# A change to a kernel

A Trainium2 kernel in raw Bass. Each change is traced through the code before it is run; then its result is given, and at the end why.

## The inputs

The reference program's inputs, by name, type and shape:

~~~text
x: float32 [1, 128, 256]
ctx_1024: float32 [1, 12544, 256]
fside_Bx16xSxS2_0: float32 [1, 16, 128, 12544]
mask_BxS2_bf1: bool [1, 12544]
L0_xattn_W_q: float32 [256, 256]
L0_xattn_W_k: float32 [256, 256]
L0_xattn_W_v: float32 [256, 256]
L0_attn_source_embedding: float32 [512, 256]
L0_attn_value_embedding: float32 [512, 256]
L0_attn_Wq: float32 [256, 1024]
L0_attn_bq: float32 [1024]
L0_attn_Wk: float32 [256, 1024]
L0_attn_bk: float32 [1024]
L0_attn_Wv: float32 [256, 1024]
L0_attn_bv: float32 [1024]
L0_attn_Wo: float32 [1024, 256]
L0_attn_bo: float32 [256]
L0_attn_ln_g: float32 [256]
L0_attn_ln_b: float32 [256]
L0_ffn_Wr: float32 [256, 8]
L0_ffn_Wg: float32 [8, 256, 512]
L0_ffn_Wu: float32 [8, 256, 512]
L0_ffn_Wd: float32 [8, 512, 256]
L0_ffn_Sg: float32 [256, 512]
L0_ffn_Su: float32 [256, 512]
L0_ffn_Sd: float32 [512, 256]
L1_xattn_Wq: float32 [256, 256]
L1_xattn_bq: float32 [256]
L1_xattn_Wk: float32 [256, 256]
L1_xattn_bk: float32 [256]
L1_xattn_Wv: float32 [256, 256]
L1_xattn_bv: float32 [256]
L1_xattn_Wo: float32 [256, 256]
L1_xattn_bo: float32 [256]
L1_attn_Win: float32 [256, 256]
L1_attn_bin_: float32 [256]
L1_attn_A_log: float32 [256, 64]
L1_attn_B: float32 [256, 64]
L1_attn_C: float32 [256, 64]
L1_attn_Dp: float32 [256]
L1_attn_dt: float32 [256]
L1_attn_Wout: float32 [256, 256]
L1_attn_bout: float32 [256]
L1_ffn_Wg: float32 [256, 8]
L1_ffn_bg: float32 [8]
L1_ffn_We: float32 [8, 256, 256]
L1_ffn_be: float32 [8, 256]
L2_xattn_Wq: float32 [256, 1024]
L2_xattn_Wk: float32 [256, 1024]
L2_xattn_Wv: float32 [256, 1024]
L2_xattn_Wo: float32 [1024, 256]
L2_attn_Wq: float32 [256, 16, 64]
L2_attn_Wkv_down: float32 [256, 64]
L2_attn_Wk_up: float32 [64, 16, 64]
L2_attn_Wv_up: float32 [64, 16, 64]
L2_attn_Wout: float32 [16, 64, 256]
L2_ffn_router_w: float32 [256, 16]
L2_ffn_router_b: float32 [16]
L2_ffn_w1: float32 [16, 256, 512]
L2_ffn_b1: float32 [16, 512]
L2_ffn_w2: float32 [16, 512, 256]
L2_ffn_b2: float32 [16, 256]
L3_xattn_Wq: float32 [256, 256]
L3_xattn_bq: float32 [256]
L3_xattn_Wk: float32 [256, 256]
L3_xattn_bk: float32 [256]
L3_xattn_Wv: float32 [256, 256]
L3_xattn_bv: float32 [256]
L3_xattn_Wo: float32 [256, 256]
L3_xattn_bo: float32 [256]
L3_attn_Wq: float32 [256, 256]
L3_attn_bq: float32 [256]
L3_attn_Wk: float32 [256, 256]
L3_attn_bk: float32 [256]
L3_attn_Wv: float32 [256, 256]
L3_attn_bv: float32 [256]
L3_attn_Wo: float32 [256, 256]
L3_attn_bo: float32 [256]
L3_ffn_Ws1: float32 [256, 1024]
L3_ffn_bs1: float32 [1024]
L3_ffn_Ws2: float32 [512, 256]
L3_ffn_bs2: float32 [256]
L3_ffn_We1: float32 [12, 256, 1536]
L3_ffn_be1: float32 [12, 1536]
L3_ffn_We2: float32 [12, 768, 256]
L3_ffn_be2: float32 [12, 256]
L3_ffn_Wr: float32 [256, 12]
L3_ffn_br: float32 [12]
~~~

## The kernel

This version passes the check below. Parts that the changes do not touch are left out, as marked.

~~~python
from contextlib import ExitStack, contextmanager
import numpy as np
import concourse.bass as bass
from concourse import mybir
F32 = mybir.dt.float32
BF16 = mybir.dt.bfloat16
U8 = mybir.dt.uint8
I32 = mybir.dt.int32
ALU = mybir.AluOpType
ACT = mybir.ActivationFunctionType
AX = mybir.AxisListType.X
P = 128
# ... lines 13 to 17 left out
GRP = 14
GC = CH // GRP
GW = GC * P
# ... lines 21 to 33 left out
    def sb(self, name, shape, dt=F32):
        return self.ctx.enter_context(self.nc.sbuf_tensor(f"{self.name}_{name}", list(shape), dt))
    def ps(self, name, shape, dt=F32):
# ... lines 37 to 44 left out
        ph = Phase(nc, ctx, name)
# ... lines 46 to 57 left out
def token_norm(nc, ph, com, xnT_ps, busy=18):
    stats, mv, rstd = ph.sb("stats", [P, 6]), ph.sb("mv", [P, 2]), ph.sb("rstd", [P, 1])
    norm_step, root_ready, xn_ready, xnT_in_psum, xnT_ready = (
        ph.sem(s) for s in ("norm_step", "root_ready", "xn_ready", "xnT_in_psum", "xnT_ready"))
# ... lines 62 to 86 left out
TURNS = 4
# ... lines 88 to 92 left out
        self.com, self.at = com, at
# ... lines 94 to 247 left out
class StateKernel:
    PER = 6
    def __init__(self, nc, ph, com, a):
        self.nc, self.com, self.a = nc, com, a
# ... lines 252 to 254 left out
        S = ph.sem
# ... lines 256 to 276 left out
    def scalar_front(self, act):
        act.wait_ge(self.loaded, 64)
        self.nc.scalar.activation(self.a_log[:, :, :], self.a_log[:, :, :], ACT.Exp, bias=0.0,
                                  scale=-1.0).then_inc(self.decay_ready, 1)
# ... lines 281 to 293 left out
    def scalar_step(self, act, g, i):
        act.wait_ge(self.k_step, g * self.n + i + 1)
        self.nc.scalar.activation(self.powers[i][:, :], self.steps[:, :], ACT.Exp, bias=0.0,
                                  scale=self.rate[:, i % KT, bass.ds(g * self.PER + i // KT, 1)]
# ... lines 298 to 326 left out
def prepare_context(nc, com, a, scr, stores):
    with phase(nc, "prep") as ph:
# ... lines 329 to 345 left out
        turn = ph.ps("turn", [P, TURNS, 512])
        work = ph.ps("work", [P, 2, 2, 512])
        norm_vector, norm_scalar, norm_tensor = token_norm(
            nc, ph, com, turn[:, 0, 0:D].rearrange("p (k n) -> p k n", k=KT), busy=0)
        S = ph.sem
# ... lines 351 to 379 left out
        def steps_at(e, g, i):
            if isinstance(g, int) and g < LATE:
                return []
            return [n for n in STEPS_AT[e].get(i, ()) if not isinstance(g, int) or n < LAST_STEPS]
        def done(e, g):
            if isinstance(g, int) and g <= LATE:
                return n_by[e] + g * n_short[e]
            return (g + 1) * n_by[e] - LATE * (n_by[e] - n_short[e])
        def filled(g):
            if isinstance(g, int) and g <= LATE:
# ... lines 390 to 397 left out
        def is_last(g):
            return isinstance(g, int) and g == GRP - 1
# ... lines 400 to 403 left out
        with nc.Block() as block:
# ... lines 405 to 475 left out
            def _(pe):
                norm_tensor(pe)
                def turn_weights(n):
                    for k in range(KT):
                        for o in range(KT):
                            last = nc.tensor.transpose(turn[:, bank_of[n], (k * KT + o) * P:(k * KT + o + 1) * P],
# ... lines 482 to 504 left out
                def turn_group(g):
                    pe.wait_ge(ctx_loaded, g * 16 + 16)
                    for t in range(TURNS):
                        pe.wait_ge(turn_copied["vs"[t % 2]], g * 2 + t // 2 + 1)
                        for j, (c, k) in enumerate(turns[4 * t:4 * t + 4]):
                            last = nc.tensor.transpose(turn[:, t, j * P:(j + 1) * P],
                                                       ctx_nat[:, c, k * P:(k + 1) * P], com.ident[:, :])
                        last.then_inc(turn_in_psum, 1)
                def group(g, plan):
                    for i, (what, j, _e) in enumerate(plan):
# ... lines 515 to 519 left out
                        elif isinstance(g, int) and 0 < g <= LATE:
                            b = len(short) + i - 2
                            e, before = short[b][2], done(short[b][2], g - 1) + rank(b)
                        elif isinstance(g, int) and g == 0:
# ... lines 524 to 530 left out
                        if what in ("s0", "k1", "k3"):
                            if isinstance(g, int) and g == 0 and what == "s0":
# ... lines 533 to 541 left out
                        elif what == "v2":
                            if isinstance(g, int) and g == 0:
# ... lines 544 to 558 left out
            def take_turned(eng, copy, g, ts, plan):
                last_block = plan[-1][1]
                for t in ts:
# ... lines 562 to 564 left out
                    if not (isinstance(g, int) and g == 0):
                        eng.wait_ge(work_full, filled(g) - (0 if last_block // 2 == t else 1))
                    n = 2 if t < 3 else 1
                    copy(ctxT[:, :, 2 * t * P:(2 * t + n) * P].rearrange("p k (c q) -> p c k q", q=P),
                         turn[:, t, 0:n * 2 * P].rearrange("p (c k q) -> p c k q", k=KT, q=P)
# ... lines 570 to 588 left out
            def _(dve):
                norm_vector(dve)
                def take_weights(n_i, n):
                    dve.wait_ge(wT_in_psum, n_i + 1)
                    if n in ("k1", "k3"):
                        for k in range(KT):
                            last = nc.vector.tensor_copy(wT[n][:, k, :].rearrange("p (e h) -> p h e", h=HEADS),
                                                         turn[:, bank_of[n], k * D:(k + 1) * D]
# ... lines 597 to 599 left out
                    nc.vector.tensor_copy(wT[n][:, :, :].rearrange("p k n -> p (k n)"),
                                          turn[:, bank_of[n], :]).then_inc(wT_ready, 1)
# ... lines 602 to 612 left out
                def group(g, plan):
# ... lines 614 to 620 left out
                    for i, (what, j, e) in enumerate(plan):
# ... lines 622 to 632 left out
                        if what == "s0":
                            nc.vector.tensor_reduce(com.mx0[:, bass.ds(g, 1)], w, mybir.AxisListType.XY, ALU.max)
# ... lines 635 to 637 left out
                        if isinstance(g, int) and g == 0 and nk == 0:
# ... lines 639 to 643 left out
                        else:
                            ins = nc.vector.scalar_tensor_tensor(
                                out=out, in0=w, scalar=bk["k3"][:, j:j + 1],
                                in1=mask[:, :].rearrange("p (b s) -> p b s", b=2), op0=ALU.add, op1=ALU.mult)
                        ins.then_inc(freed["v"], 1)
                        nk += 1
                        if isinstance(g, int) and g == LATE - 1 and i == FRONT_AT["v"]:
                            states.vector_front(dve)
                take_turned(dve, nc.vector.tensor_copy, 0, (0, 2), plan)
                each_group(dve, group)
                states.vector_end(dve)
            @block.scalar
            def _(act):
                norm_scalar(act)
                act.wait_ge(qfT_ready, 1)
                def group(g, plan):
                    nk = 0
                    for i, (what, j, e) in enumerate(plan):
                        if i == len(plan) - 1 and not is_last(g):
                            take_turned(act, nc.scalar.copy, g + 1, (1, 3), plan)
                        if e == "s":
                            take_values(act, nc.scalar.copy, g, what, j, i).then_inc(freed["s"], 1)
                            if isinstance(g, int) and g == LATE - 1 and i == FRONT_AT["s"]:
                                states.scalar_front(act)
                            if not isinstance(g, int) and i == 10:
                                act.wait_ge(states.rate_ready, KT)
                                act.wait_ge(states.steps_step, 3)
                            for step in steps_at("s", g, i):
                                states.scalar_step(act, g - LATE, step)
                        elif what in ("k1", "k3"):
                            parts = kparts[nk % 2]
                            act.wait_ge(parts_stored[nk % 2], (g * 2 + nk // 2 + 1) * 16 * N_COPIES)
                            act.wait_ge(freed["v"], done("v", g) + rank(i))
                            nc.scalar.copy(parts[:, 0, :], kf[nk % 2][:, :]).then_inc(hi_ready, 1)
                            act.wait_ge(rest_ready, g * 4 + nk + 1)
                            nc.scalar.copy(parts[:, 1, :], kf[nk % 2][:, :]).then_inc(mid_ready, 1)
                            nk += 1
                take_turned(act, nc.scalar.copy, 0, (1, 3), plan)
                each_group(act, group)
            @block.gpsimd
            def _(pool):
                nc.gpsimd.memset(ones_tile[:, :], 1.0).then_inc(ones_ready, 1)
                nc.gpsimd.memset(vst["v3"][:, :, :, 16:17], 1.0).then_inc(ones_set, 1)
                nc.gpsimd.memset(fill_value[:, :], high_parts(1e8)[2]).then_inc(ones_set, 1)
                for row in (2, 1):
                    pool.wait_ge(ones_set, 4 - row)
                    nc.gpsimd.affine_select(out=fill_value[:, :], in_=fill_value[:, :], compare_op=ALU.is_ge,
                                            fill=high_parts(1e8)[row - 1], base=-row, pattern=[[0, 1]],
                                            channel_multiplier=1).then_inc(ones_set, 1)
                states.on_pool(pool)
                with pool.Fori(0, GRP) as g:
                    for nk in range(4):
                        k, parts = kf[nk % 2], kparts[nk % 2]
                        pool.wait_ge(hi_ready, g * 4 + nk + 1)
                        nc.gpsimd.tensor_tensor(k[:, :], k[:, :], parts[:, 0, :], ALU.subtract).then_inc(rest_ready, 1)
                        pool.wait_ge(mid_ready, g * 4 + nk + 1)
                        nc.gpsimd.tensor_tensor(parts[:, 2, :], k[:, :], parts[:, 1, :],
                                                ALU.subtract).then_inc(parts_ready, 1)
def common(nc, ctx):
    class Shared:
        pass
    com, scr = Shared(), Shared()
    def sb(name, shape, dt=F32):
        return ctx.enter_context(nc.sbuf_tensor("all_" + name, shape, dt))
    com.x, com.xn, com.xnT = sb("x", [P, D]), sb("xn", [P, D]), sb("xnT", [P, KT, P])
    com.ident, com.identb = sb("ident", [P, P]), sb("identb", [P, P], BF16)
    com.root = sb("root", [P, 1])
    com.S, com.mx0 = sb("S", [P, SK]), sb("mx0", [P, GRP])
    com.k_rev = sb("k_rev", [P, KT, P])
    scr.ctxT = nc.dram_tensor("scratch_ctxT", [P, KT, SK], F32).ap()
    scr.fill = nc.dram_tensor("scratch_fill", [1, 6, SK], BF16).ap()
    scr.kstack = {n: nc.dram_tensor("scratch_" + n, [len(p), D, SK], BF16).ap() for n, p in PIECES.items()}
    scr.att1 = nc.dram_tensor("scratch_att1", [HEADS, P, 16], F32).ap()
    scr.v = {n: nc.dram_tensor("scratch_" + n, [HEADS, P, CH, w], F32).ap()
             for n, w in (("v1", 16), ("v2", 64), ("v3", 17))}
    return com, scr
R = 7
LAG = 3
def head_stream(nc, ph, com, heads, vw, att, v_src, q=None, k_half=None, k_loads=None, bias=None, ring=R, lag=LAG,
                by_vector=(1, 3, 5, 8, 10, 12), q_cur=None,
# ... lines 724 to 730 stand in the diff
    bank_of = [b % 3 for b in range(2 * GRP - 1)] + [1]
    user_before = [max(n for n in range(-2 * GRP, b) if bank_of[n] == bank_of[b]) for b in range(2 * GRP)]
    order = [GRP - 2, GRP - 1] + list(range(GRP - 2))
    key_pieces = ((GRP - 2, GRP), (0, GRP // 2), (GRP // 2, GRP - 2))
    last_chunks = ph.sb("last_chunks", [P, 2 * GW]) if heads > 1 else None
    def chunk_at(odd, c):
        if odd and c >= GRP - 2:
            return last_chunks[:, (c - GRP + 2) * GW:(c - GRP + 3) * GW]
        return com.S[:, c * GW:(c + 1) * GW]
    out_ps = ph.ps("out", [P, 512])
    sum_ps = out_ps[:, P:2 * P]
    tiles = P // vw // 2 if vw < 64 else P // vw if vw < P else 1
    if tiles > 1:
        out_parts, select = ph.sb("out_parts", [P, P]), ph.sb("select", [P, vw])
        parts_ready, summed, cleared = ph.sem("parts_ready"), ph.sem("summed"), ph.sem("cleared")
    if bias is not None:
        bias_tile = [ph.sb(f"bias{i}", [P, 2 * GW]) for i in range(GRP // 2)]
        bias_loaded = [ph.sem(f"bias_loaded{i}") for i in range(GRP // 2)]
    S = ph.sem
    scores_full, scores_taken, negmax_ready, max_step = (
        S("scores_full"), S("scores_taken"), S("negmax_ready"), S("max_step"))
    exp_done, turned, weighed, rowsum_taken, out_step, out_taken = (
        S(s) for s in ("exp_done", "turned", "weighed", "rowsum_taken", "out_step", "out_taken"))
    copied = {"v": S("copied_by_vector"), "s": S("copied_by_scalar")}
    k_loaded = [S(f"k_loaded{j}") for j in range(3)]
    v_loaded = [S(f"v_loaded{j}") for j in range(2 if heads > 1 else GRP)]
    held, held_by_vector = S("held"), S("held_by_vector")
    by = ["v" if c in by_vector else "s" for c in range(GRP)]
    n_by = {e: by.count(e) for e in "vs"}
    by_last = by if heads == 1 else ["s" if c % 3 == 2 else "v" for c in range(GRP)]
    def copier(h, c):
        return by_last[c] if isinstance(h, int) and h == heads - 1 else by[c]
    def copies_done(h, c):
        order = by_last if isinstance(h, int) and h == heads - 1 else by
        return (h + 1) * n_by[order[c]] + order[:c + 1].count(order[c])
    more_scores = scores_ps is not None
    class Run:
        pass
    run = Run()
    run.turned_ps, run.turned = turned_ps, turned
    run.exp_done, run.out_taken, run.scores_full, run.negmax = exp_done, out_taken, scores_full, negmax
    run.rowmax, run.negmax_ready, run.max_step = rowmax, negmax_ready, max_step
    def load_keys(sp, h, j, first):
        if k_loads is not None:
            if not first:
                last_used = order.index(key_pieces[j][1] - 1)
                hold(sp, held, scores_full, (h - 1) * 2 * GRP + 2 * last_used + 2)
            for dst, src in k_loads(h, j):
                sp.dma_start(dst, src).then_inc(k_loaded[j], 16)
    def load_bias(sp, h, i, first):
        if bias is not None:
            if not first:
                hold(sp, held, scores_taken, (h - 1) * 2 * GRP + 4 * (i + 1) + 2)
            sp.dma_start(bias_tile[i][:, :], bias(h, i)).then_inc(bias_loaded[i], 16)
    def load_values(sp, h, j, first):
        if not first:
            hold(sp, held, weighed, (h - 1) * GRP + GRP // 2 * (j + 1) + ring)
        if heads == 1:
            for at in range(GRP // 2):
                c = j * (GRP // 2) + at
                before_values(sp, c)
                sp.dma_start(v_half[j][:, at * GC:(at + 1) * GC, :], v_src(h, c)).then_inc(v_loaded[c], 16)
            return
        sp.dma_start(v_half[j][:, :, :], v_src(h, j)).then_inc(v_loaded[j], 16)
    def load_first_head(sp):
        load_keys(sp, 0, 0, True)
        load_bias(sp, 0, 0, True)
        load_keys(sp, 0, 1, True)
        for i in range(1, 4):
            load_bias(sp, 0, i, True)
        load_keys(sp, 0, 2, True)
        for i in range(4, GRP // 2):
            load_bias(sp, 0, i, True)
        load_keys(sp, 1, 0, False)
        load_bias(sp, 1, 0, False)
        load_bias(sp, 1, 1, False)
        load_keys(sp, 1, 1, False)
        load_bias(sp, 1, 2, False)
        load_values(sp, 0, 0, True)
        load_bias(sp, 1, 3, False)
        load_keys(sp, 1, 2, False)
        load_bias(sp, 1, 4, False)
        load_values(sp, 0, 1, True)
        for i in range(5, GRP // 2):
            load_bias(sp, 1, i, False)
    def load_head(sp, k, v, first=False):
        for i in range(GRP // 2):
            if k is not None:
                load_bias(sp, k, i, first)
                if i == 0:
                    load_keys(sp, k, 0, first)
                if i == 3:
                    load_keys(sp, k, 1, first)
                if i == 6:
                    load_keys(sp, k, 2, first)
            if v is not None:
                if i == 3:
                    load_values(sp, v, 0, first)
                if i == 6:
                    load_values(sp, v, 1, first)
    def on_sync(sp):
        sp.sem_inc(scores_taken, 2)
        sp.sem_inc(weighed, ring)
        sp.sem_inc(rowsum_taken, 1)
        sp.sem_inc(out_taken, 1)
        for e in "vs":
            sp.sem_inc(copied[e], n_by[e])
        if heads == 1:
            load_head(sp, 0, 0, True)
        else:
            load_first_head(sp)
            with sp.Fori(0, heads - 2) as h:
                load_head(sp, h + 2, h + 1)
            load_head(sp, None, heads - 1)
    n_k = len(k_loads(0, 0)) if k_loads is not None else 0
    def scores(pe, h, p):
        c = order[p]
        for j, (first_chunk, _) in enumerate(key_pieces):
            if c == first_chunk:
                pe.wait_ge(k_loaded[j], (h + 1) * 16 * n_k)
        for half, b in enumerate((2 * p, 2 * p + 1)):
            if not (isinstance(h, int) and user_before[b] < 0):
                pe.wait_ge(scores_taken, h * 2 * GRP + user_before[b] + 1 + 2)
            j, at = (2 * c + half) // GRP, (2 * c + half) % GRP
            nc.tensor.matmul(scores_ps[bank_of[b]][:, 0:HB], q[:, bass.ds(h * P, P)],
                             k_half[j][:, at * HB:(at + 1) * HB], start=True, stop=True).then_inc(scores_full, 1)
    def turn(pe, h, c, odd):
        pe.wait_ge(exp_done, h * GRP + c + 1)
        if c >= 2:
            pe.wait_ge(copied[copier(h, c - 2)], copies_done(h, c - 2))
        elif not (isinstance(h, int) and h == 0):
            pe.wait_ge(copied[copier(h - 1, c - 2 + GRP)], copies_done(h - 1, c - 2 + GRP))
        for i in range(GC):
            last = nc.tensor.transpose(turned_ps[c % 2][:, i * P:(i + 1) * P],
                                       chunk_at(odd, c)[:, i * P:(i + 1) * P], com.ident[:, :])
        last.then_inc(turned, 1)
    def weigh(pe, h, c):
        if heads == 1:
            pe.wait_ge(v_loaded[c], 16)
        elif c % (GRP // 2) == 0:
            pe.wait_ge(v_loaded[c // (GRP // 2)], h * 16 + 16)
        if c == 0:
            pe.wait_ge(out_taken, h + 1)
        pe.wait_ge(copied[copier(h, c)], copies_done(h, c))
        for i in range(GC):
            k = c * GC + i
            v = v_half[k // (CH // 2)][:, k % (CH // 2), :]
            if tiles > 1:
                at = k % tiles * (P // tiles)
                last = nc.tensor.matmul(out_ps[at:at + vw, 0:P], v, pT[c % ring][:, i * P:(i + 1) * P],
                                        start=(k < tiles), stop=(k >= CH - tiles))
                continue
            last = nc.tensor.matmul(out_ps[:, 0:vw], pT[c % ring][:, i * P:(i + 1) * P],
                                    v, start=(k == 0), stop=(k == CH - 1))
        last.then_inc(weighed, 1)
    def sum_tiles(pe, h):
        pe.wait_ge(parts_ready, h + 1)
        nc.tensor.matmul(sum_ps[:, 0:vw], out_parts[:, :], select[:, :], start=True, stop=True).then_inc(summed, 1)
# ... lines 889 to 897 stand in the diff
                sum_tiles(pe, h - 1)
        if beside is not None:
            beside(pe)
        if tiles > 1 and not following:
            sum_tiles(pe, h)
    def on_tensor(pe, before_scores=lambda pe, h: None, beside=None):
        if tiles > 1:
            pe.wait_ge(cleared, 1)
        if more_scores:
            before_scores(pe, 0)
            for c in range(GRP):
                if ctx_loaded is not None and c % 2 == 0:
                    pe.wait_ge(ctx_loaded[c // 2], 16)
                scores(pe, 0, c)
        if heads > 1:
            before_scores(pe, 1)
            tensor_head(pe, 0, 0, True, first=True)
            with pe.Fori(0, heads // 2 - 1) as i:
                for odd in (1, 0):
                    tensor_head(pe, i * 2 + 2 - odd, odd, True)
        tensor_head(pe, heads - 1, (heads - 1) % 2, False, first=heads == 1, beside=beside)
    def copy_turned(eng, copy, h, c):
        eng.wait_ge(turned, h * GRP + c + 1)
        eng.wait_ge(weighed, h * GRP + c + 1)
        copy(pT[c % ring][:, :], turned_ps[c % 2][:, 0:GW]).then_inc(copied[copier(h, c)], 1)
    def take_scores(dve, h, p, odd):
        if bias is not None and p % 2 == 0:
            dve.wait_ge(bias_loaded[p // 2], h * 16 + 16)
        for half, b in enumerate((2 * p, 2 * p + 1)):
            if bias is not None:
                hold(dve, held_by_vector, scores_full, h * 2 * GRP + b + 1)
            else:
                dve.wait_ge(scores_full, h * 2 * GRP + b + 1)
            out, s = chunk_at(odd, order[p])[:, half * HB:(half + 1) * HB], scores_ps[bank_of[b]][:, 0:HB]
            if bias is not None:
                nc.vector.tensor_tensor_reduce(out, s, bias_tile[b // 4][:, b % 4 * HB:(b % 4 + 1) * HB], 1.0, -3.4e38,
                                               ALU.add, ALU.max, rowmax[:, b:b + 1]).then_inc(scores_taken, 1)
# ... lines 935 to 947 stand in the diff
        dve.wait_ge(rowsum_taken, h + 2)
        nc.vector.reciprocal(inverse[:, :], total[:, :]).then_inc(out_step, 1)
        dve.wait_ge(out_step, h + 1)
        dve.wait_ge(weighed, h * GRP + GRP + ring)
        if tiles > 1:
            nc.vector.tensor_copy(out_parts[:, :], out_ps[:, 0:P]).then_inc(parts_ready, 1)
        else:
            divide(dve, h, out_ps)
    def divide(dve, h, product):
        nc.vector.tensor_scalar(att[:, bass.ds(h * vw, vw)], product[:, 0:vw], inverse[:, 0:1], None,
                                ALU.mult).then_inc(out_taken, 1)
    def vector_head(dve, h, odd, following, first=False, beside=None):
        for c in range(GRP):
            if tiles > 1 and c == 3 and not first:
                dve.wait_ge(summed, h)
                divide(dve, h - 1, sum_ps)
                if beside is not None:
                    beside(dve)
            if copier(h, c) == "v":
                copy_turned(dve, nc.vector.tensor_copy, h, c)
# ... lines 968 to 974 stand in the diff
            nc.vector.memset(out_ps[:, 0:P], 0.0)
            nc.vector.reduce_sum(select[:, :], com.ident[:, :].rearrange("p (a e) -> p e a", a=tiles)[:, 0:vw, :],
                                 AX).then_inc(cleared, 1)
# ... lines 978 to 986 stand in the diff
                for odd in (1, 0):
                    vector_head(dve, i * 2 + 2 - odd, odd, True)
        vector_head(dve, heads - 1, (heads - 1) % 2, False, first=heads == 1, beside=beside)
        if tiles > 1:
            dve.wait_ge(summed, heads)
            divide_last(dve, sum_ps, inverse, out_taken)
        dve.wait_ge(out_taken, heads + 1)
    def scalar_head(act, h):
        for c in range(GRP + 2):
            if c < GRP:
                if c == 0:
# ... lines 998 to 1004 stand in the diff
    def on_scalar(act):
        for h in range(heads):
            scalar_head(act, h)
    run.on_sync, run.on_tensor, run.on_vector, run.on_scalar = on_sync, on_tensor, on_vector, on_scalar
    return run
def head_stream_turned(nc, ph, com, att, keys, q, sum_ps):
    ring, lag, VW = 7, 4, 17
    tiles = 4
    MX = STACK["k3"]
    kt, v_half, k_loaded, v_loaded, fill_loaded = keys.kt, keys.v_half, keys.k_loaded, keys.v_loaded, keys.fill_loaded
    pT = [ph.sb(f"pT{i}", [P, GW]) for i in range(ring)]
    rowmax, nm, nm_parts = ph.sb("rowmax", [P, 2 * GRP]), ph.sb("nm", [P, 1]), ph.sb("nm_parts", [P, 3], BF16)
    inverse = ph.sb("inverse", [P, 1])
    out_parts, select = ph.sb("out_parts", [P, P]), ph.sb("select", [P, VW])
    turned_ps = [ph.ps(f"turned{i}", [P, 1024]) for i in range(2)]
    scores_ps = [ph.ps(f"scores{i}", [P, 512]) for i in range(2)] + [sum_ps]
    out_ps = ph.ps("out", [P, 512])
    sum_ps = out_ps[:, P:2 * P]
    nmT_ps = scores_ps[1][:, 0:256].bitcast(BF16)
    S = ph.sem
    scores_full, scores_taken, nm_step, nm_ready, nmT_in_psum, q_ready = (
        S(s) for s in ("scores_full", "scores_taken", "nm_step", "nm_ready", "nmT_in_psum", "max_in_q"))
    turned_full, exp_done, weighed, parts_ready, summed, out_step, out_taken, cleared, held = (
        S(s) for s in ("turned_full", "exp_done", "weighed", "parts_ready", "summed", "out_step", "out_taken",
                       "cleared", "held"))
    N_K = 1
    NB = 2 * GRP
    EARLY = 4
    per_slot = [2] * 12 + [0, 0]
    assert EARLY + sum(per_slot) == NB
    first_bank = [EARLY + sum(per_slot[:c]) for c in range(GRP)]
    class Run:
        pass
    run = Run()
    def on_sync(sp):
        sp.sem_inc(exp_done, 2)
        sp.sem_inc(weighed, ring)
        sp.sem_inc(parts_ready, 1)
        def load_k(h, s, i):
            hold(sp, held, turned_full, (h - 2) * GRP + keys.pieces[i][1] // GW)
            keys.load_k(sp, h, s, i)
        def load_v(h, j):
            hold(sp, held, weighed, (h - 1) * GRP + GRP // 2 * (j + 1) + ring)
            keys.load_v(sp, h, j)
        with sp.Fori(0, HEADS // 2 - 1) as i:
            for s in range(2):
                load_k(i * 2 + s + 2, s, 0)
                load_k(i * 2 + s + 2, s, 1)
                load_v(i * 2 + s + 1, 0)
                load_k(i * 2 + s + 2, s, 2)
                load_v(i * 2 + s + 1, 1)
        for j in range(2):
            load_v(HEADS - 1, j)
    def scores(pe, h, s, b):
        j, at = b // GRP, b % GRP
        for i, (first_key, _) in enumerate(keys.pieces):
            if b * HB == first_key:
                pe.wait_ge(k_loaded[s][i], (h // 2 + 1 if isinstance(h, int) else h[0] + 1) * 16 * N_K)
        hh = h if isinstance(h, int) else h[0] * 2 + h[1]
        if b >= 3:
            pe.wait_ge(scores_taken, hh * NB + b - 2)
        elif not (isinstance(hh, int) and hh == 0):
            if b == 0:
                pe.wait_ge(scores_taken, hh * NB)
            elif b == 1:
                pe.wait_ge(q_ready, hh)
        nc.tensor.matmul(scores_ps[b % 3][:, 0:HB], q[:, bass.ds(hh * P, P)],
                         kt[s][j][:, at * HB:(at + 1) * HB], start=True, stop=True).then_inc(scores_full, 1)
    def turned(pe, h, s, c):
        pe.wait_ge(exp_done, h * GRP + c + 1)
        for i in range(GC):
            k = c % (GRP // 2) * GC + i
            last = nc.tensor.matmul(turned_ps[c % 2][:, i * P:(i + 1) * P],
                                    kt[s][c // (GRP // 2)][:, k * P:(k + 1) * P], q[:, bass.ds(h * P, P)],
                                    start=True, stop=True)
        last.then_inc(turned_full, 1)
    def weigh(pe, h, c):
        if c % (GRP // 2) == 0:
            pe.wait_ge(v_loaded[c // (GRP // 2)], h * 16 + 16)
        if c == 0:
            pe.wait_ge(parts_ready, h + 1)
            if not (isinstance(h, int) and h == 0):
# ... lines 1087 to 1137 left out
    def take_scores(dve, h, b):
        dve.wait_ge(scores_full, h * NB + b + 1)
        nc.vector.reduce_max(rowmax[:, b:b + 1], scores_ps[b % 3][:, 0:HB], AX).then_inc(scores_taken, 1)
    def maxima(dve, h):
        n = 6
        dve.wait_ge(scores_taken, (h + 1) * NB)
        nc.vector.reduce_max(nm[:, :], rowmax[:, :], AX).then_inc(nm_step, 1)
# ... lines 1145 to 1178 left out
    def on_vector(dve):
        nc.vector.memset(out_ps[:, 0:P], 0.0)
        nc.vector.reduce_sum(select[:, :], com.ident[:, :].rearrange("p (a e) -> p e a", a=tiles)[:, 0:VW, :],
                             AX).then_inc(cleared, 1)
# ... lines 1183 to 1195 left out
    def on_scalar(act):
        turn = 4
        with act.Fori(0, HEADS // turn) as g:
            for c in range(turn * GRP):
                act.wait_ge(turned_full, g * turn * GRP + c + 1)
                act.wait_ge(weighed, g * turn * GRP + c + 1)
                nc.scalar.activation(pT[c % ring][:, :], turned_ps[c % 2][:, 0:GW], ACT.Exp).then_inc(exp_done, 1)
# ... lines 1203 to 1248 left out
def cross_attention_16(nc, com, a, scr, layer, begun, load_next, keys=None):
# ... lines 1250 to 1255 left out
    with phase(nc, n + "x") as ph:
# ... lines 1257 to 1281 left out
        else:
            run = head_stream(nc, ph, com, HEADS, 16, att, v_src, q=q_stack, k_half=k_half,
                              k_loads=k_load,
                              bias=lambda h, i: fside[0, bass.ds(h, 1), :, (i - 1) % 7 * 2 * GW:((i - 1) % 7 + 1) * 2 * GW]
# ... lines 1286 to 1296 left out
        with nc.Block() as block:
# ... lines 1298 to 1361 left out
            def _(dve):
# ... lines 1363 to 1388 left out
                else:
                    nc.vector.reduce_sum(place_of[:, :], com.ident[:, :].rearrange("p (a e) -> p e a", e=16),
                                         AX).then_inc(places_ready, 1)
                    nc.vector.reduce_sum(row_of[:, :], com.ident[:, :].rearrange("p (a e) -> p a e", e=16),
                                         AX).then_inc(places_ready, 1)
# ... lines 1394 to 1430 left out
def l2_cross_attention(nc, com, a, scr, ahead, spare, load_next):
# ... lines 1432 to 1441 left out
    with phase(nc, "l2x") as ph:
        S = ph.sem
# ... lines 1444 to 1493 left out
        with nc.Block() as block:
# ... lines 1495 to 1558 left out
            def _(pe):
# ... lines 1560 to 1585 left out
                def weigh(pair, odd, u):
# ... lines 1587 to 1589 left out
                    if u == 0 and not (isinstance(h, int) and h == 0):
# ... lines 1591 to 1618 left out
                def tensor_head(pair, odd, first=False, second=False, last=False):
                    h = pair * 2 + odd
                    if last:
# ... lines 1622 to 1625 left out
                        for u in range(UNITS):
# ... lines 1627 to 1629 left out
                            if u == 5:
                                for e in range(7):
                                    turn = nc.tensor.transpose(scores_ps[0][:, e * P:(e + 1) * P],
                                                               att[:, e * P:(e + 1) * P], com.ident[:, :])
                                turn.then_inc(attT_in_psum, 1)
# ... lines 1635 to 1690 left out
            def _(dve):
# ... lines 1692 to 1699 left out
                def top_of_blocks(h):
                    dve.wait_ge(maxed, (h + 1) * UNITS)
                    nc.vector.reduce_max(top[:, :], tops[:, :].rearrange("p (b t) -> p t b", t=P), AX).then_inc(top_ready, 1)
                def take_largest(h):
                    dve.wait_ge(top_turned, h + 1)
                    nc.vector.reduce_max(largest[:, :], top_ps, AX).then_inc(largest_ready, 1)
# ... lines 1706 to 1718 left out
                def sum_of(h, odd):
                    dve.wait_ge(added, (h + 1) * UNITS)
                    nc.vector.reduce_sum(sum_of_blocks[:, :], sums[odd][:, :].rearrange("p (b t) -> p t b", t=P),
                                         AX).then_inc(blocks_summed, 1)
# ... lines 1723 to 1750 left out
                nc.vector.reduce_sum(select[:, :], com.ident[:, :].rearrange("p (a e) -> p e a", a=2),
                                     AX).then_inc(cleared, 1)
# ... lines 1753 to 1786 left out
                nc.vector.reduce_sum(sum_of_blocks[:, :], sums[1][:, :].rearrange("p (b t) -> p t b", t=P),
                                     AX).then_inc(blocks_summed, 1)
# ... lines 1789 to 1796 left out
            def _(act):
# ... lines 1798 to 1810 left out
                def copy_minus(h):
                    act.wait_ge(minus_full, h + 1)
                    if not (isinstance(h, int) and h == 0):
                        act.wait_ge(shifted, h * UNITS)
                    nc.scalar.copy(minus[:, :], minus_ps).then_inc(minus_ready, 1)
                def exponential(h, u):
                    act.wait_ge(shifted, h * UNITS + u + 1)
                    nc.scalar.activation(in_memory(u), in_memory(u), ACT.Exp).then_inc(exp_done, 1)
# ... lines 1819 to 1855 left out
def gate_steps(nc, ph, com, E, top, eps=0.0, tau=None):
# ... lines 1857 to 1861 left out
    def on_vector(dve, logits_ps, bias=None):
# ... lines 1863 to 1869 left out
        if bias is None:
            then(nc.vector.tensor_copy(lg[:, 0:E], logits_ps))
        else:
            then(nc.vector.tensor_tensor(lg[:, 0:E], logits_ps, bias, ALU.add))
        if tau is not None:
            then(nc.vector.tensor_scalar(lg[:, 0:E], lg[:, 0:E], 1.0 / tau, None, ALU.mult))
        then(nc.vector.reduce_max(big[:, :], lg[:, 0:E], AX))
# ... lines 1877 to 1887 left out
        then(nc.vector.reduce_sum(wsum[:, :], marked[:, 0:E], AX))
# ... lines 1889 to 1893 left out
    def on_scalar(act):
        act.wait_ge(gate_step, 3 if tau is None else 4)
        nc.scalar.activation(prob[:, 0:E], lg[:, 0:E], ACT.Exp, bias=big[:, 0:1], scale=1.0,
# ... lines 1897 to 1899 left out
    def __init__(self, nc, ph, com, at, name, E, router, ups, down, router_bias=None, up_bias=None, down_bias=None, shared=None):
# ... lines 1901 to 1952 left out
def experts(nc, com, a, name, begun, top, hid, act_func, act_at, lin_at=None, U=1, T=4, eps=0.0, tau=None,
# ... lines 1954 to 1960 left out
    with phase(nc, name) as ph:
        S = ph.sem
# ... lines 1963 to 1999 left out
        with nc.Block() as block:
# ... lines 2001 to 2079 left out
            def activate(act, n, r, t_n, bias_at):
# ... lines 2081 to 2088 left out
                else:
                    for t in range(t_n):
                        last = nc.scalar.activation(dst[:, t * P:(t + 1) * P], act_ps[r][:, t * P:(t + 1) * P], act_func,
                                                    bias=bias_at(t), scale=1.0)
# ... lines 2093 to 2192 left out
        S = ph.sem
# ... lines 2194 to 2269 left out
class FewKeys:
    def __init__(self, nc, ph, com, keys, width, qm, kT, v, mask):
        self.nc, self.ph, self.com, self.keys, self.width = nc, ph, com, keys, width
# ... lines 2273 to 2277 left out
        S = ph.sem
# ... lines 2279 to 2287 left out
        (self.scores_full, self.masked, self.max_step, self.exp_done, self.inverse_ready, self.probs_ready, self.turned,
         self.pT_ready, self.out_full, self.att_ready, self.att_turned, self.attT_ready) = (S(s) for s in (
             "scores_full", "masked", "max_step", "exp_done", "inverse_ready", "probs_ready", "turned", "pT_ready",
             "out_full", "att_ready", "att_turned", "attT_ready"))
    def on_tensor(self, pe):
# ... lines 2293 to 2301 left out
        def turn(r):
            pe.wait_ge(self.probs_ready, r + 1)
            if r >= 2:
                pe.wait_ge(self.pT_ready, r - 1)
            for b in range(4):
                last = nc.tensor.transpose(self.t_ps[r % 2][:, b * P:(b + 1) * P], self.e[r][:, b * P:(b + 1) * P],
                                           self.com.ident[:, :])
            last.then_inc(self.turned, 1)
# ... lines 2310 to 2328 left out
        for r in range(self.rounds):
            turn(r)
# ... lines 2331 to 2340 left out
    def on_vector(self, dve):
        nc, per, keys = self.nc, self.per, self.keys
        steps = 0
        def maximum(r):
# ... lines 2345 to 2351 left out
            nc.vector.reduce_max(self.big[:, cols], self.e[r][:, :].rearrange("p (h s) -> p h s", h=per),
                                 AX).then_inc(self.max_step, 1)
            dve.wait_ge(self.max_step, 2 * r + 1)
            nc.vector.tensor_scalar(self.big[:, cols], self.big[:, cols], -1.0, None, ALU.mult).then_inc(self.max_step, 1)
# ... lines 2356 to 2378 left out
    def on_scalar(self, act):
        nc, per, keys = self.nc, self.per, self.keys
        def exponents(r):
            act.wait_ge(self.max_step, 2 * r + 2)
            for j in range(per):
                h = r * per + j
                last = nc.scalar.activation(self.e[r][:, j * keys:(j + 1) * keys], self.e[r][:, j * keys:(j + 1) * keys],
                                            ACT.Exp, bias=self.big[:, h:h + 1], scale=1.0,
# ... lines 2387 to 2410 left out
        S = ph.sem
# ... lines 2412 to 2487 left out
def l2_attention(nc, com, a, begun, load_next):
    W, LD = 64, a["L2_attn_Wkv_down"].shape[1]
    AW = HEADS * W
    NT = AW // P
    with phase(nc, "l2a") as ph:
        S = ph.sem
# ... lines 2494 to 2583 left out
def l1_state_space(nc, com, a, weights, ahead, load_next):
    RING = 4
    with phase(nc, "l1a") as ph:
        S = ph.sem
# ... lines 2588 to 2605 left out
        with nc.Block() as block:
# ... lines 2607 to 2666 left out
            def _(dve):
# ... lines 2668 to 2676 left out
                for l in range(P):
                    for t in range(KT):
                        if l >= RING:
                            dve.wait_ge(conv_done, (l - RING) * KT + t + 1)
                        nc.vector.tensor_tensor_reduce(out=products[:, l % RING, t, 0:l + 1],
                                                       in0=com.k_rev[:, t, P - 1 - l:P], in1=uT[:, t, 0:l + 1],
                                                       op0=ALU.mult, op1=ALU.add, scale=1.0, scalar=0.0,
# ... lines 2684 to 2692 left out
def l0_attention(nc, com, a, begun, load_next):
    W = 64
    VW = W + 1
    AW = HEADS * W
    NT, ST = AW // P, a["L0_attn_source_embedding"].shape[0] // P
    TILES = ST + 1
    Q = ST
    with phase(nc, "l0a") as ph:
        S = ph.sem
# ... lines 2702 to 2705 left out
        bias, bvT = {"k": begun.bk, "q": ph.sb("bq", [P, AW])}, ph.sb("bvT", [P, NT])
# ... lines 2707 to 2740 left out
        with nc.Block() as block:
            @block.sync
            def _(sp):
                for m in "qv":
                    sp.dma_start(w[m][:, :, :], a["L0_attn_W" + m].rearrange("(k p) n -> p k n", p=P)).then_inc(w_loaded[m], 16)
                    if m == "q":
                        sp.dma_start(bias[m][:, :], a["L0_attn_bq"].partition_broadcast(P)).then_inc(w_loaded[m], 16)
# ... lines 2748 to 2841 left out
            def _(act):
# ... lines 2843 to 2851 left out
                def exponential(i):
                    act.wait_ge(low_ready, i + 1)
                    nc.scalar.activation(low[i % 2][:, :], low[i % 2][:, :], ACT.Exp).then_inc(exp_low, 1)
                def square(i):
                    act.wait_ge(feature_ready, i + 1)
                    nc.scalar.activation(low[i % 2][:, :], feature[:, i, :], ACT.Square,
                                         bias=minus_one[:, 0:1]).then_inc(square_ready, 1)
# ... lines 2859 to 2881 left out
                for r in range(NT):
# ... lines 2883 to 2885 left out
                    nc.scalar.activation(probs[r % 4], scores_ps[r % 2][:, :], ACT.Exp).then_inc(exp_done, 1)
# ... lines 2887 to 2889 left out
            def _(dve):
                def shift(i):
                    m = "q" if i == Q else "k"
                    dve.wait_ge(w_loaded[m], 32)
                    for half in range(2):
                        c = slice(half * 512, (half + 1) * 512)
                        dve.wait_ge(product_full, 2 * i + half + 1)
                        nc.vector.tensor_tensor(feature[:, i, c], product_ps[i % 2][half][:, :], bias[m][:, c],
# ... lines 2898 to 2909 left out
                def sum_squares(i):
                    dve.wait_ge(square_ready, i + 1)
                    nc.vector.reduce_sum(inverse[:, i, :], low[i % 2][:, :].rearrange("p (h e) -> p h e", e=W),
                                         AX).then_inc(squares_summed, 1)
# ... lines 2914 to 2989 left out
        com, scr = common(nc, ctx)
# ... lines 2991 to 3055 left out
    for i, (shape, dtype) in enumerate(_OUTS):
# ... lines 3057 to 3061 left out
~~~

## The check

Each version is built for the chip and then run in the instruction-level simulator with its race detector on. The run must end, and the outputs must be finite and agree with the reference within bounds. A version can fail by a data race, a semaphore race, a deadlock, NaN or inf, wrong values, a read of memory that it has not written, or a refusal by the build. The simulator fills memory that was never written with NaN and refuses most reads of bytes that still belong to an earlier tile.

## Change 1, to the kernel above

~~~diff
--- before.py
+++ after.py
@@ -724,7 +724,7 @@
                 ctxT=None, ctx_loaded=None, sum_ps=None, before_values=None):
     v_half = [ph.sb(f"v_half{j}", [P, CH // 2, vw]) for j in range(2)]
     pT = [ph.sb(f"pT{i}", [P, GW]) for i in range(ring)]
-    rowmax, negmax = ph.sb("rowmax", [P, 2 * GRP]), ph.sb("negmax", [P, 1])
+    rowmax, negmax = ph.sb("rowmax", [P, 2 * GRP]), ph.sb("negmax", [P, 2])
     rowsum, total, inverse = ph.sb("rowsum", [P, GRP]), ph.sb("total", [P, 1]), ph.sb("inverse", [P, 1])
     turned_ps = [ph.ps(f"turned{i}", [P, 1024]) for i in range(2)]
     scores_ps = [ph.ps(f"scores{i}", [P, 512]) for i in range(2)] + [sum_ps] if q is not None else None
@@ -889,9 +889,9 @@
     def tensor_head(pe, h, odd, following, first=False, beside=None):
         for c in range(GRP + lag):
             if c < GRP:
-                turn(pe, h, c, odd)
                 if following:
                     scores(pe, h + 1, c)
+                turn(pe, h, c, odd)
             if c >= lag:
                 weigh(pe, h, c - lag)
             if tiles > 1 and c == 1 and not first:
@@ -935,13 +935,13 @@
             else:
                 nc.vector.tensor_scalar(out, s, 1.0, -3.4e38, ALU.mult, ALU.max,
                                         accum_out=rowmax[:, b:b + 1]).then_inc(scores_taken, 1)
-    def max_of(dve, h, rowmax_ap=None):
+    def max_of(dve, h, odd, rowmax_ap=None):
         if rowmax_ap is None:
             dve.wait_ge(scores_taken, (h + 1) * 2 * GRP + 2)
             rowmax_ap = rowmax[:, :]
-        nc.vector.reduce_max(negmax[:, :], rowmax_ap, AX).then_inc(max_step, 1)
+        nc.vector.reduce_max(negmax[:, odd:odd + 1], rowmax_ap, AX).then_inc(max_step, 1)
         dve.wait_ge(max_step, h + 1)
-        nc.vector.tensor_scalar(negmax[:, :], negmax[:, :], -1.0, None, ALU.mult).then_inc(negmax_ready, 1)
+        nc.vector.tensor_scalar(negmax[:, odd:odd + 1], negmax[:, odd:odd + 1], -1.0, None, ALU.mult).then_inc(negmax_ready, 1)
     def leave(dve, h):
         dve.wait_ge(exp_done, h * GRP + GRP)
         nc.vector.reduce_sum(total[:, :], rowsum[:, :], AX).then_inc(rowsum_taken, 1)
@@ -968,7 +968,7 @@
             if following:
                 take_scores(dve, h + 1, c, 1 - odd)
         if following:
-            max_of(dve, h + 1)
+            max_of(dve, h + 1, 1 - odd)
         leave(dve, h)
     def on_vector(dve, beside=None, divide_last=None):
         if tiles > 1:
@@ -978,9 +978,9 @@
         if more_scores:
             for c in range(GRP):
                 take_scores(dve, 0, c, 0)
-            max_of(dve, 0)
+            max_of(dve, 0, 0)
         else:
-            max_of(dve, 0, com.mx0[:, :])
+            max_of(dve, 0, 0, com.mx0[:, :])
         if heads > 1:
             vector_head(dve, 0, 0, True, first=True)
             with dve.Fori(0, heads // 2 - 1) as i:
@@ -998,7 +998,7 @@
                     act.wait_ge(negmax_ready, h + 1)
                     act.wait_ge(rowsum_taken, h + 1)
                 s = chunk_at(h % 2, c)
-                nc.scalar.activation(s, s, ACT.Exp, bias=negmax[:, 0:1], scale=1.0,
+                nc.scalar.activation(s, s, ACT.Exp, bias=negmax[:, h % 2:h % 2 + 1], scale=1.0,
                                      accum_out=rowsum[:, c:c + 1]).then_inc(exp_done, 1)
             if c >= 2 and copier(h, c - 2) == "s":
                 copy_turned(act, nc.scalar.copy, h, c - 2)
~~~

### Trace

1. The diff, hunk by hunk.
 - `negmax` grows from `[P, 1]` to `[P, 2]` fp32 in SBUF.
 - `tensor_head`: on PE, `scores(pe, h + 1, c)` moves ahead of `turn(pe, h, c, odd)`. This touches the three score banks, the turned banks, `scores_full`, `turned`, and indirectly the chunks of `com.S` and `last_chunks`.
 - `max_of` takes `odd` and writes and negates column `odd` of `negmax`.
 - `vector_head` passes `1 - odd` for head h+1.
 - `on_vector` passes 0 for head 0, in both branches.
 - `scalar_head` reads `negmax[:, h % 2:h % 2 + 1]` as bias.

2. Column parity. `vector_head(dve, 0, 0, True)` calls `max_of(dve, 1, 1)`. In the loop the calls are `vector_head(dve, i * 2 + 2 - odd, odd, True)`. With i=0, odd=1 gives h=1 and `max_of(2, 0)`; odd=0 gives h=2 and `max_of(3, 1)`. The last head is `(heads - 1) % 2` with following False, so it has no max. The reader is `for h in range(heads): scalar_head(act, h)`, where h is a plain integer and `h % 2` is static. Writer and reader name the same column for every head. Both columns are written before their first read, since `negmax_ready >= h + 1` is waited on. With heads == 1 only column 0 is used, and `[P, 1]` slices are legal outputs and bias operands.

3. What the old PE order protected. Previously all scores of h+1 full meant `turn(h, 13)` done, which had waited `exp_done` h*14+14, so overwriting a single `negmax` was safe. Now `scores(h+1, 13)` precedes `turn(h, 13)`. Can `max_of(h+1)` overwrite a bias still being read? The DVE can reach it while ACT runs exp(h, 13), which reads column h%2. `max_of(h+1)` writes the other column. The earlier reader of that column is head h-1, and the DVE passed `leave(dve, h - 1)` with `dve.wait_ge(exp_done, h * GRP + GRP)` (h there being h-1) before starting `vector_head(h)`. For h=0, column 1 has no earlier reader. The second column carries exactly this hazard.

4. Score chunks overwritten in SBUF. `order` is 12, 13, 0, 1, ..., 11. Position p of head h+1 is written by the DVE after `scores_full`. Has PE finished reading the old bytes? At p=2 the target is chunk 0 of `com.S`, last read by `turn(h, 0)`. PE now issues scores(0), turn(0), scores(1), turn(1), scores(2), so turn(0) precedes. At p=7 the target is chunk 5 and turn(h, 5) precedes. At p=13 the target is chunk 11, and turn(h, 11) and even turn(h, 12) precede. The Trainium skill, in the TensorE page, says that matmuls start and complete in program order, so the `scores_full` increment covers those transposes. The slack was two chunks plus the current one; it is now two minus none, still enough.

5. Positions 0 and 1 write chunks 12 and 13. `chunk_at(odd, c)` uses `last_chunks` for odd heads and `com.S` for even ones. Head h+1 thus writes the buffer of head h-1, whose `turn(h-1, 12)` and `turn(h-1, 13)` are in the previous `tensor_head`. The chunk-13 buffer of head h, which the late `turn(h, 13)` reads, is not the target. Closed.

6. ACT writing in place for head h+1. It waits `negmax_ready >= h + 2`, which no longer implies turn(h, 13). exp(h+1, 0..11) writes chunks whose turns precede scores(h+1, 13). exp(h+1, 12) and exp(h+1, 13) write the opposite buffer. ACT has also executed its own `copy_turned(h, 13)` after `turned >= h*14+14`. No overlap.

7. `rowsum`: exp(h+1, 0) waits `act.wait_ge(rowsum_taken, h + 1)` in its own h, which needs `leave(h)` after all exps of h. `leave` still comes after `max_of`. `rowmax` is written and read by the DVE, and its next overwrite follows `dve.wait_ge(max_step, h + 1)`.

8. Score banks. `bank_of` is 0,1,2 repeating to b=26, and b=27 takes 1. `user_before` gives b=0 → -4, b=1 → -1, b=2 → -2, then b-3, and 27 → 25. Every write still waits `scores_taken` for its own earlier user, independently of `turn`. PE at c=0, h+1=1: b=0 waits 28-4+1+2=27, and b=1 waits 30. Head 0 gives 2+28=30, all taken before `vector_head`. No collision follows.

9. Does the earlier wait make a cycle? scores(h+1, c) for a middle c=7 needs b=11 and b=12 taken; b=12 is the first half of p=6. The DVE takes it in its iteration 6, after any `copy_turned(h, 6)`, which needs turn(h, 6), already issued by PE. For c=8 it needs b=14, in DVE iteration 7, behind turn(h, 7). For c=13, b=27 needs b=25, the second half of p=12, after any DVE `copy_turned(h, 12)`; it needs turn(h, 12), already issued. Such a copy also waits `weighed` h*14+13, which with the initial 7 means weigh(5), issued at PE iteration 10. None waits on turn(h, c).

10. The DVE pause at c==3: `dve.wait_ge(summed, h)`. PE issues `sum_tiles(pe, h - 1)` at its c==1, whose `parts_ready` comes from the preceding `leave`. PE's scores at c==1 needs only DVE iteration 0. scores at c=4 needs p=3 taken, after that divide, which needs no later PE work. weigh(h, 0) at c=5 waits `out_taken`, supplied by the same divide. No cycle.

11. ACT side: turn(h, c) waits exp(h, c) and copy(h, c-2). ACT issues exp(c) before its copy(c-2), and exp(c) needs only its copy(c-3), for which turn(c-3) suffices. Delaying turn(c) behind scores(c) leaves that chain open-ended.

12. Loads. In the first head, SP holds for keys of head 1 at `scores_full` 4, 18 and 28, and for bias up to `scores_taken` 30, all met by head 0's opening scores. In steady state, keys of h+1 sit behind bias holds on `scores_taken` of head h and `load_values(h, 0)`, which needs `weighed` (h-1)*14+14, met in the previous `tensor_head`. The previous SP trip's last hold, `load_values(h, 1)`'s counterpart, for head h-1, asks for head h-2's weighs. In trip index h-1 SP loads values of h, so its final hold asks for weighed (h-1)*14+14+7, meaning all of head h-1, also complete before `tensor_head(h)`. Through their loads, scores of h+1 therefore never wait on turn(h, 0).

13. `run.negmax` is exported to callers. Any uses are in left-out lines; a `[:, 0:1]` use would remain valid, and nothing printed shows a full-width one. The `[P, 2]` tile adds 4 bytes per partition, so no space sum is made.

14. Weighing. The riskiest new access is `max_of(h+1)` writing `negmax` while ACT still reads head h's bias; the column `odd:odd + 1` and `leave`'s `exp_done` wait close it. Next is the DVE store over `com.S`, closed by turn(h, c-2) preceding scores(h+1, c). No printed cycle or unordered access remains, so the forecast is a pass, with any unseen users of `run.negmax` as the residual risk.

Verdict before the run: it passes the check (chance of passing: 87 in 100).

### Result

The version failed with a data race.

~~~text
PsumBankConflict: PSUM bank conflict (core 0): DVE READ(l1x_scores1) and the earlier PE WRITE(l1x_scores1) both use PSUM bank 6, partitions 0-31, and nothing orders them: the earlier instruction is PE instruction #1999 and engine DVE is only synchronized with PE instructions through #1997.
Prior Instruction I-3830 :  PE Matmult out=[dt.float32@l1x_scores1_set:[[512, 128], [1, 448]]] in=[dt.bfloat16@l1x_k_half1_set+4928:[[6272, 128], [1, 448]], dt.bfloat16@l1x_q_stack_set+128:[[2048, 128], [1, 128]]] start_tensor_calc=True stop_tensor_calc=True tile_size=(128, 128) tile_position=(0, 0)  update:S[l1x_scores_full]++1
Current Instruction I-5408 : DVE TENSOR_TENSOR_REDUCE_ADD_MAX out=[dt.float32@all_S_set+10304:[[12544, 128], [1, 448]], dt.float32@l1x_rowmax_set+27:[[28, 128], [1, 1]]] in=[dt.float32@l1x_scores1_set:[[512, 128], [1, 448]], dt.float32@l1x_bias6_set+1344:[[1792, 128], [1, 448]], -340000000000000000000000000000000000000, 1] isa_opcode=174 verify=True op_name=TENSOR_TENSOR_REDUCE_ADD_MAX rd1_en=True subdim=0 shape=CustomDveShape.TTSS imm2=0.0 row=1 perf_max=0 stateful=False 
~~~

## Trying a fix

The prior matmul writes `scores1` from `q_stack` at 128 and `k_half1` at 4928 = 11 * 448: head 1, chunk 12, second half, b=1. The DVE reads `scores1` into `all_S` at 10304 = 23 * 448 and `rowmax` 27: head 0, b=27, synchronized only through PE #1997. Step 8 counts a wait for 30 here, but `if not (isinstance(h, int) and user_before[b] < 0):` skips it: `h + 1` is the integer 1 and `user_before[1]` is -1. Formerly `turn(pe, 0, 0, 0)` came first, and its `exp_done` wait implied `max_of` of head 0. Moving `scores` ahead exposed the missing wait. Only head 0 may skip it. Adding `h == 0` restores waits 27, 30 and 29 for b=0, 1 and 2, and keeps the new order. `head_stream_turned` already tests `hh == 0`.

~~~diff
--- before.py
+++ after.py
@@ -850,5 +850,5 @@
                 pe.wait_ge(k_loaded[j], (h + 1) * 16 * n_k)
         for half, b in enumerate((2 * p, 2 * p + 1)):
-            if not (isinstance(h, int) and user_before[b] < 0):
+            if not (isinstance(h, int) and h == 0 and user_before[b] < 0):
                 pe.wait_ge(scores_taken, h * 2 * GRP + user_before[b] + 1 + 2)
             j, at = (2 * c + half) // GRP, (2 * c + half) % GRP
~~~

Head 1 now waits for the last readers of all three banks. `scores_taken` reaches 2 + 28 = 30 from head 0 alone, before the DVE needs any turn, so the waits add no cycle. Later heads run with loop values and already waited. No storage or increment count changes. The remaining risk is a second ordering that the early turn supplied, likely in left-out callers or the body of `hold`; the printed chunk, key and bias waits hold, so a pass is expected. Chance of passing: 88 in 100.

The patched version passed the check.

The run confirms that the added `h == 0` closes the fault and that no second one shows in the check; the patched version was not run on a chip. The patch cures the fault and keeps the whole change. "Restores waits 27, 30 and 29" is false: the guard never emitted them for head 1. Of the three, only 30 was missing as an order: head 0's b=27 had waited for 28, and b=2 follows `turn(0, 0)`.

## Why change 1 failed

The deciding rule is on the Trainium skill's PSUM page: a TensorE write and a VectorE read of one bank and quadrant must be kept apart by a semaphore, or they can collide, and a colliding reader mostly gets wrong data. Before the change, the `exp_done` wait in `turn` stood in for the missing one. On a chip, a matmul that lands early also replaces scores not yet read, so the result can be wrong there too (not run).

The trace in hindsight. Step 8 went wrong. It says "Every write still waits `scores_taken` for its own earlier user" and "PE at c=0, h+1=1: b=0 waits 28-4+1+2=27, and b=1 waits 30". Those numbers come from the wait's formula alone; the guard above it was never evaluated. The printed call `tensor_head(pe, 0, 0, True, first=True)` shows that h is a Python integer there, while the loop heads are not. Step 14's "No printed cycle or unordered access remains" rests on that.

Step 3 listed what the old order protected, but only for `negmax`; the `exp_done` wait in `turn` was also the bank guard of head 1's first tiles. Step 4's slack is misstated: at position c the chunk stored is c - 2, and the last turn issued is now c - 1, formerly c, so one chunk of slack remains instead of two. Its conclusion stands.

To carry over. When instructions move ahead of a block that contains waits, evaluate each moved instruction's own wait guard in every iteration, the peeled ones with integer indices included, and find which wait of the block covered the ones the guard skips.
